# A change to a kernel

A Trainium2 kernel in raw Bass. Each change is traced through the code before it is run; then its result is given, and at the end why.

## The inputs

From the reference program:

~~~python
kernel_name = 'mk_recurrent_d1_jaxref_r8_e1f749'
~~~

The reference program's inputs, by name, type and shape:

~~~text
L0_attn_hidden_states: float32 [4, 256, 512]
L0_attn_in_proj_w: float32 [18560, 512]
L0_attn_conv_w: float32 [10240, 1, 4]
L0_attn_conv_b: float32 [10240]
L0_attn_dt_bias: float32 [128]
L0_attn_D: float32 [128]
L0_attn_norm_w: float32 [8192]
L0_attn_out_proj_w: float32 [512, 8192]
L0_ffn_gate_w: float32 [16, 512]
L0_ffn_u: float32 [896, 512]
L0_ffn_g: float32 [896, 512]
L0_ffn_d: float32 [512, 896]
~~~

## The kernel

This version passes the check below. Parts that the changes do not touch are left out, as marked.

~~~python
from contextlib import ExitStack
import numpy as np
import concourse.bass as bass
from concourse import mybir
ALU = mybir.AluOpType
ACT = mybir.ActivationFunctionType
F32 = mybir.dt.float32
F32R = mybir.dt.float32r
U32 = mybir.dt.uint32
P = 128
T = 1024
H = 512
KT = H // P
NH, HD = 128, 64
G = 8
GH = NH // G
NTT = T // P
NX = 10
NJ = 8
NE, FI = 16, 56
NF = NE * FI // P
LO = 32
EPS = 1e-5
RING = 4
# ... lines 25 to 27 left out
NCP = NX * 5 + 2 * NJ
C_DV, C_NW = NX * 5, NX * 5 + NJ
# ... lines 30 to 42 left out
def is_last(g, half):
    return isinstance(g, int) and g == G - 1 and half == 1
# ... lines 45 to 56 left out
    at = order_of(g, half).index(b) + d
# ... lines 58 to 60 left out
        before = (g, 0) if half == 1 else (-1, 1) if isinstance(g, int) and g == 0 else (g - 1, 1)
# ... lines 62 to 65 left out
        after = following(g, half)
# ... lines 67 to 90 left out
    before = (g, 0) if half == 1 else (-1, 1) if isinstance(g, int) and g == 0 else (g - 1, 1)
# ... lines 92 to 107 left out
def build(nc, hid, wstream, wdt, cparams, dtb, rw, consts, sel, out):
    with ExitStack() as ctx:
# ... lines 110 to 116 left out
        dt_scr = nc.dram_tensor("dt_scr", [P, G, 2, 2 * P // 2], F32).ap()
        gate_scr = nc.dram_tensor("gate_scr", [T // 2, H], F32).ap()
        xT_hi = sb("xT_hi", [P, KT, T], F32R)
        xT_lo = sb("xT_lo", [P, KT, T], F32R)
# ... lines 121 to 123 left out
        wo_hi = sb("wo_hi", [P, NJ, H], F32R)
        wo_lo = sb("wo_lo", [P, NJ, H], F32R)
        yT_hi = sb("yT_hi", [P, NJ, H], F32R)
        yT_lo = sb("yT_lo", [P, NJ, H], F32R)
        acc = sb("acc", [P, NTT, H])
# ... lines 129 to 131 left out
        part = sb("part", [P, 4, H])
        bc = sb("bc", [P, 2, H])
        gm = sb("gm", [P, 2, 2, 3 * P])
        conv = sb("conv", [P, 2, H])
        thx = sb("thx", [P, 2, H])
        thg = sb("thg", [P, 2, H])
        sq = sb("sq", [P, H])
        sqsum = sb("sqsum", [P, H])
        selr = sb("selr", [P, NF, P], F32R)
        rw2 = sb("rw2", [P, KT, 2 * NE], F32R)
        cst = sb("cst", [P, C_A])
        dtg = sb("dtg", [P, 2, 2, 4, GH])
        cpar = sb("cpar", [P, NCP])
        par = sb("par", [P, NCP])
        msq = sb("msq", [P, 4])
        rstd = sb("rstd", [P, 4])
        mhalf = sb("mhalf", [P, 4])
        st6 = sb("st6", [P, NTT, 6])
        mv2 = sb("mv2", [P, NTT, 2])
# ... lines 151 to 153 left out
        pj = [psum(f"pj{i}", [P, H]) for i in range(2)]
        pr = [psum(f"pr{i}", [P, H]) for i in range(4)]
        sc = psum("sc", [P, H])
        tb = psum("tb", [P, H])
        ob = pr[3]
# ... lines 159 to 165 stand in the diff
            msp ms rs o acc fin out outs""".split()
        S = {n: sem("s_" + n) for n in names}
        s_load = [sem(f"s_load{i}") for i in range(RING)]
        s_hid = [sem(f"s_hid{i}") for i in range(NTT)]
        s_gout = [sem(f"s_gout{i}") for i in range(4)]
        s_back = [sem(f"s_back{i}") for i in range(NTT)]
# ... lines 172 to 175 left out
        def at(g, half, per, k):
            if isinstance(g, int):
                return max(g * (2 * per) + half * per + k, 0) + 1
            return g * (2 * per) + (half * per + k + 1)
        def oindex(g, k):
            return g * NJ + (NF + k)
        def landed(g, c):
            return g * (16 * GSEQ // RING) + 16 * (c // RING + 1)
        def slot(g, half, b):
            n = index(g, half, b) if isinstance(g, int) else index(0, half, b)
            return n % RING
        def bank(g, half, b):
            n = index(g, half, b) if isinstance(g, int) else index(0, half, b)
# ... lines 189 to 208 left out
        dt_raw = conv[:, 0:2, :]
# ... lines 210 to 224 left out
        gate_t = [bc[:, 0, :], bc[:, 1, :], conv[:, 0, :], conv[:, 1, :]] + [part[:, t, :] for t in range(4)]
# ... lines 226 to 228 left out
        def _(sp):
            for i in range(NTT):
                nc.sync.dma_start(acc[:, i, :], hid[i * P:(i + 1) * P, :]).then_inc(s_hid[i], 16)
# ... lines 232 to 236 left out
            nc.sync.dma_start(wdt_raw, wdt).then_inc(S["pw"], 16)
            nc.sync.dma_start(dtb_t, dtb).then_inc(S["tail"], 16)
            nc.sync.dma_start(a_t, consts[:, C_A:C_A + NH]).then_inc(S["tail"], 16)
            nc.sync.dma_start(iota, consts[:, C_IOTA:C_IOTA + NE]).then_inc(S["tail"], 16)
            nc.sync.dma_start(selraw, sel).then_inc(S["tail"], 16)
            nc.sync.dma_start(cpar[:, :], cparams[0]).then_inc(S["cpar"], 16)
# ... lines 243 to 267 left out
            def load_piece(g, half, s, i):
                before = piece_before(g, half, s, i, RING)
                if before[0] == "o":
                    sp.wait_ge(S["ol"], oindex(before[1], before[3]) + 1)
                elif before[0] == "b":
                    sp.wait_ge(S["wl"], index(*before[1:]) + 1)
                elif FSEQ[before[1]][0] == "o":
                    sp.wait_ge(S["ol"], FSEQ[before[1]][2] + 1)
                else:
                    sp.wait_ge(S["wl"], FW.index(FSEQ[before[1]]) + 1)
# ... lines 278 to 283 left out
            def load_exponents(g, half, n):
                sp.wait_ge(S["y"], at(g, half, NJ, n - NDEC + 1))
# ... lines 286 to 289 left out
            def load_dt(g, half):
                sp.wait_ge(S["xdt"], at(g, half, NJ, -NJ))
                gs = slice(g, g + 1) if isinstance(g, int) else bass.ds(g, 1)
                sp.wait_ge(S["exp"], at(g, half, NJ, -NJ))
                src = dt_scr[:, gs, half, :].rearrange("p o x -> p (o x)")
                nc.sync.dma_start(dtg[:, half].rearrange("p k t h -> p (k t h)"), src).then_inc(s_dt[half], 16)
            def load_parameters(g):
                sp.wait_ge(S["cps"], 2 * g)
                nxt = cparams[bass.ds(g, 1)].rearrange("o p c -> (o p) c")
                nc.sync.dma_start(cpar[:, :], nxt).then_inc(S["cpar"], 16)
            def step(g, half, s):
                if s % 2 == 0 and has_pair(g, half, s + 2):
                    load_exponents(*pair(g, half, s + 2))
                for i in range(len(pieces(g, half, s))):
                    load_piece(g, half, s, i)
                if s % 2 == 0 and has_pair(g, half, s + 3):
                    load_exponents(*pair(g, half, s + 3))
                if isinstance(g, int):
                    return
                if s == 5 and half == 0:
                    load_parameters(g + 1)
                if s == 1 and half == 1:
                    load_dt(g + 1, 0)
                if s == 1 and half == 0:
                    load_dt(g, 1)
# ... lines 315 to 331 left out
            for i in range(4):
                sp.wait_ge(s_gout[i], 16)
            def back(i):
                if i < 4:
                    nc.sync.dma_start(gate_t[i], gate_scr[i * P:(i + 1) * P, :]).then_inc(s_back[i], 16)
                nc.sync.dma_start(hid_t[i], hid[i * P:(i + 1) * P, :]).then_inc(s_back[i], 16)
            sp.wait_ge(S["bcp"], at(G - 1, 1, 1, 1))
            sp.wait_ge(S["silu"], at(G - 1, 1, NX, NX))
            sp.wait_ge(S["wl"], index(G - 1, 1, LAST[-1]) + 1)
            sp.wait_ge(S["ol"], oindex(G - 1, NJ))
            for t in range(4):
                back(t)
            for t in range(4):
                sp.wait_ge(S["y"], at(G - 1, 1, NJ, 5 if t < 3 else 6))
                back(4 + t)
            for n, i in enumerate(FINISH):
# ... lines 348 to 355 stand in the diff
        @block.tensor
        def _(pe):
            for name in "bcp xt y msp o".split():
                nc.tensor.sem_inc(S[name], 1)
            def product(dst, hi_w, lo_w, hi_x, lo_x, first, last):
                nc.tensor.matmul(dst, hi_w, hi_x, start=first, stop=False)
                nc.tensor.matmul(dst, hi_w, lo_x, start=False, stop=False)
                return nc.tensor.matmul(dst, lo_w, hi_x, start=False, stop=last)
            def channels(dst, i, half):
                tok = slice(half * H, (half + 1) * H)
                for k in range(KT):
                    mm = product(dst, w_hi[:, i % RING, k, :], w_lo[:, i % RING, k, :],
                                 xT_hi[:, k, tok], xT_lo[:, k, tok], k == 0, k == KT - 1)
                mm.then_inc(S["pr"], 1)
            def turn_tile(i):
                pe.wait_ge(S["xn"], i + 1)
                if i >= 4:
                    pe.wait_ge(S["xT_lo"], i - 3)
                for k in range(KT):
                    mm = nc.tensor.transpose(tbank[i % 4][:, k * P:(k + 1) * P], acc[:, i, k * P:(k + 1) * P], ident)
                mm.then_inc(S["xn_T"], 1)
            def router():
                pe.wait_ge(S["rwl"], 1)
                pe.wait_ge(S["xT_lo"], NTT)
                for i in range(2):
                    tok = slice(i * H, (i + 1) * H)
                    for k in range(KT):
                        nc.tensor.matmul((ob, pr[2])[i][0:2 * NE, :], rw2[:, k, :], xT_hi[:, k, tok],
                                         start=k == 0, stop=False)
                        mm = nc.tensor.matmul((ob, pr[2])[i][0:NE, :], rw2[:, k, 0:NE], xT_lo[:, k, tok],
                                              start=False, stop=k == KT - 1)
                    mm.then_inc(S["rt_q"], 1)
            def router_turn():
                pe.wait_ge(S["rt_c"], 2)
                for i in range(NTT):
                    mm = nc.tensor.transpose(tb[:, i * 2 * NE:(i + 1) * 2 * NE],
                                             logit_rows[:, i // 4, (i % 4) * P:(i % 4 + 1) * P],
                                             ident[0:2 * NE, 0:2 * NE])
                mm.then_inc(S["rt_p"], 1)
            def steps_in():
                pe.wait_ge(S["wdt_lo"], 1)
                for i in range(2):
                    tok = slice(i * H, (i + 1) * H)
                    for k in range(KT):
                        mm = product((sc, pr[2])[i][:, :], wo_hi[:, 7, k * P:(k + 1) * P], wo_lo[:, 7, k * P:(k + 1) * P],
                                     xT_hi[:, k, tok], xT_lo[:, k, tok], k == 0, k == KT - 1)
                    mm.then_inc(S["pdt"], 1)
            def steps_turn():
                for i in range(2):
                    pe.wait_ge(S["dt_raw"], i + 1)
                    for t in range(4):
                        mm = nc.tensor.transpose((ob, sc)[i][:, t * P:(t + 1) * P], dt_raw[:, i, t * P:(t + 1) * P], ident)
                    mm.then_inc(S["dt_T"], 1)
            def expert_in(half, f, part):
                e, i = half * NF + f, 2 * f + part
                pe.wait_ge(S["wl"], half * 2 * NF + i + 1)
                if part == 0 and half == 0 and f == 0:
                    pe.wait_ge(S["xT_lo"], 4)
                if e >= 2:
                    pe.wait_ge(S["fau"], 2 * (e - 2) + 1 + part)
                channels(fbank[e % 2][part], half * 2 * NF + i, half)
# ... lines 417 to 419 left out
            def expert_weights(half, f):
                e = half * NF + f
# ... lines 422 to 426 left out
                nc.tensor.matmul(tb[:, :], selr[:, f, :], wT[half], start=True, stop=True).then_inc(S["fw"], 1)
            def experts_out(half, t):
                i = 4 * half + t
                if t == 0:
                    pe.wait_ge(S["flo"], NF * (half + 1))
                    pe.wait_ge(S["ol"], NF)
                    pe.wait_ge(S["cs_t"], 2)
                if i >= 2:
                    pe.wait_ge(S["fg"], i - 1)
# ... lines 436 to 441 stand in the diff
                for i in range(NTT):
                    mm = nc.tensor.matmul((sc[:, :], ob[:, :])[i // 4][:, (i % 4) * P:(i % 4 + 1) * P], dA[:, i, :],
                                          tri3[:, 0:P], start=True, stop=True)
                    if i % 4 == 3:
                        mm.then_inc(S["cs_p"], 1)
                for b in range(4):
                    both = pr[2][:, b * P:(b + 1) * P]
                    nc.tensor.matmul(both, dA[:, 2 * b, :], tri3[:, P:2 * P], start=True, stop=False)
                    mm = nc.tensor.matmul(both, dA[:, 2 * b + 1, :], tri3[:, 0:P], start=False, stop=True)
                mm.then_inc(S["cs_p"], 1)
            def cumulate_turn():
                pe.wait_ge(S["cs_c"], 2)
                for i in range(NTT):
                    mm = nc.tensor.transpose((sc[:, :], ob[:, :])[i // 4][:, (i % 4) * P:(i % 4 + 1) * P],
                                             cs_t[:, i // 2, 2 * (i % 2), :], ident)
                    if i % 4 == 3:
                        mm.then_inc(S["cs_T"], 1)
            def route():
                pe.wait_ge(S["rt_s"], 1)
                pe.wait_ge(S["dt_raw"], 2)
                for i in range(NTT):
                    mm = nc.tensor.transpose((tb[:, :], pr[2][:, :])[i // 4][0:NE, (i % 4) * P:(i % 4 + 1) * P],
                                             wr[:, i, :], ident)
                mm.then_inc(S["rt_T"], 1)
            def idle(columns):
                nc.tensor.matmul(pr[0][:, 0:columns], zeros[:, 0:P], zeros[:, 0:columns], start=True, stop=True)
            pe.wait_ge(S["zero"], 1)
            for i in range(3):
                idle(H)
            pe.wait_ge(S["consts"], 16)
# ... lines 472 to 520 left out
            def channel_block(g, half, b):
                pe.wait_ge(S["wl"], index(g, half, b) + 1)
                before = shifted(g, half, b, -2)
                if before is None:
                    pe.wait_ge(S["fau"], 2 * (2 * NF - 1) - 1 + b[1])
                elif before[2][0] == "g":
                    pe.wait_ge(S["sg"], at(before[0], before[1], NJ, before[2][1] + 1))
                else:
                    m = before[2][1]
                    pe.wait_ge(S["conv"], at(*of_half(before[0], before[1], m), 3 * NX, 3 * (m + 1)))
                tokens = half if b[0] == "g" else of_half(0, half, b[1])[1]
                channels(bank(g, half, b)[:, :], slot(g, half, b), tokens)
            def bc_products(g, half):
                pe.wait_ge(S["silu"], at(g, half, NX, 2))
                before = (g, 0) if half == 1 else (g - 1, 1)
                pe.wait_ge(S["acc"], at(*before, 4, 3))
                for b in range(2):
                    t0 = 2 * b * P
                    nc.tensor.matmul(pr[1 + b][:, 0:2 * P], bc[:, 0, t0:t0 + P], bc[:, 1, t0:t0 + 2 * P],
                                     start=True, stop=True)
                    mm = nc.tensor.matmul(pr[1 + b][:, 2 * P:3 * P], bc[:, 0, t0 + P:t0 + 2 * P],
                                          bc[:, 1, t0 + P:t0 + 2 * P], start=True, stop=True)
                mm.then_inc(S["bcp"], 1)
            def x_turn(g, half, j):
# ... lines 545 to 549 left out
                for t in range(4):
                    mm = nc.tensor.transpose(tb[:, t * P:(t + 1) * P], xc[:, j, t * P:(t + 1) * P], ident)
                mm.then_inc(S["xt"], 1)
            def scan(g, half, j):
# ... lines 554 to 558 left out
                elif j % 2 == 1:
                    pe.wait_ge(S["acc"], at(g, half, 4, 1 if j == 3 else 4))
                for b in range(2):
# ... lines 562 to 566 left out
                    for h in range(2):
                        hd = slice(h * HD, (h + 1) * HD)
                        mm = nc.tensor.matmul(yb[j][hd, c0 + P:c0 + 2 * P], xdt[:, j % 2, 2 * b + 1, hd],
                                              decay[:, j % NDEC, 2 * h + b, 2 * P:3 * P], start=False, stop=True)
                mm.then_inc(S["y"], 1)
            def square_sums(g, half):
                pe.wait_ge(S["sa"], at(g, half, NJ - 1, 0))
                pe.wait_ge(S["xdt"], at(g, half, NJ, 0 if isinstance(g, int) and g == G else 2))
                for t in range(4):
                    mm = nc.tensor.matmul(tb[:, t:t + 1], sqsum[:, t * P:(t + 1) * P], ones, start=True, stop=True)
                mm.then_inc(S["msp"], 1)
            def out_part(t, pairs):
                for k in pairs:
                    mm = product(pr[t][:, :], yT_hi[:, k, t * P:(t + 1) * P], yT_lo[:, k, t * P:(t + 1) * P],
                                 wo_hi[:, k, :], wo_lo[:, k, :], k == 0, k == NJ - 1)
                return mm
            def out_first(g, half, t):
# ... lines 584 to 587 left out
                pe.wait_ge(S["acc"], at(g, half, 4, t + 1))
                if t in (0, 3):
                    pe.wait_ge(S["u"], at(g, half, NJ, 4 if t == 0 else NJ))
                if t == 1 and not is_last(g, half):
                    pe.wait_ge(S["gm"], at(*following(g, half), 2, 2))
# ... lines 593 to 599 left out
            def out_of_step(g, half, s):
# ... lines 601 to 603 left out
                elif s == 0:
# ... lines 605 to 607 left out
            def step(g, half, s, with_out=True):
                mine = blocks(g, half, s)
                if mine[0][0] == "g":
                    channel_block(g, half, mine[0])
                    mine = mine[1:]
                if s == 1 and with_out:
                    square_sums(g, half)
                if mine:
                    channel_block(g, half, mine[0])
                if s == 5 and not is_last(g, half):
                    bc_products(*following(g, half))
                if s != 1 and has_pair(g, half, s + 1):
                    x_turn(*pair(g, half, s + 1))
                if s % 2 == 1 and has_pair(g, half, s):
                    scan(g, half, s - 1)
                    scan(g, half, s)
                if len(mine) > 1:
                    channel_block(g, half, mine[1])
                if with_out:
                    out_of_step(g, half, s)
                if s == 1:
                    x_turn(*pair(g, half, s + 1))
# ... lines 630 to 641 stand in the diff
                    step(g, 0, s)
                for s in range(NJ):
                    step(g, 1, s)
                for s in range(5):
                    step(g + 1, 0, s)
# ... lines 647 to 660 left out
        def _(act):
            for name in "tap tanh exp tg yhi sq".split():
                nc.scalar.sem_inc(S[name], 1)
            def turned(i):
                act.wait_ge(S["xn_T"], i + 1)
                nc.scalar.activation(xT_hi[:, :, i * P:(i + 1) * P],
                                     tbank[i % 4].rearrange("p (k t) -> p k t", k=KT), ACT.Copy
                                     ).then_inc(S["xT_hi"], 1)
            def split_first(s):
                kind, half, i = FSEQ[s]
                act.wait_ge(s_load[s % RING], 16 * (s // RING + 1))
                if kind == "o":
                    nc.scalar.activation(wo_hi[:, i, :], stg[:, s % RING, :], ACT.Copy).then_inc(S["oh"], 1)
                else:
                    n = half * 2 * NF + i if kind == "w" else WF + i
                    if n >= RING:
                        act.wait_ge(S["pr"], n - RING + 1)
                    nc.scalar.activation(w_dest(n, 0), stg[:, s % RING, :], ACT.Copy).then_inc(S["wh"], 1)
            def expert_tanh(e):
                act.wait_ge(S["pr"], 2 * e + 1)
                if e >= 2:
                    act.wait_ge(S["fau"], 2 * (e - 2) + 2)
                nc.scalar.activation(thx[:, e % 2, :], fbank[e % 2][0], ACT.Tanh, scale=0.5).then_inc(S["fth"], 1)
            def expert_hi(e):
                act.wait_ge(S["fh"], e + 1)
                if e == NF:
                    act.wait_ge(S["fo"], 4)
# ... lines 688 to 696 stand in the diff
                    split_first(FPOS[p])
            nc.scalar.dma_start(cst[:, :], consts[:, 0:C_A]).then_inc(S["consts"], 16)
            nc.scalar.dma_start(rw_raw, rw).then_inc(S["frl"], 16)
            for i in range(4):
                turned(i)
                split_first(i)
            act.wait_ge(S["frl"], 16)
            nc.scalar.activation(rw2[:, :, 0:NE], rw_raw3, ACT.Copy).then_inc(S["rwh"], 1)
# ... lines 705 to 715 left out
            act.wait_ge(S["pw"], 16)
            nc.scalar.activation(wo_hi[:, 7, :], wdt_raw, ACT.Copy).then_inc(S["wdt_hi"], 1)
            expert_tanh(2)
            split_first(FPOS[FSTEP[2][0]])
            for i in range(2):
                act.wait_ge(S["rt_q"], i + 1)
                nc.scalar.activation(logit_rows[:, i, :], (ob, pr[2])[i][0:2 * NE, :], ACT.Copy).then_inc(S["rt_c"], 1)
# ... lines 723 to 726 left out
            for i in range(2):
                act.wait_ge(S["pdt"], i + 1)
                nc.scalar.activation(dt_raw[:, i, :], (sc, pr[2])[i][:, :], ACT.Copy).then_inc(S["dt_raw"], 1)
# ... lines 730 to 732 left out
            act.wait_ge(S["wz"], 2)
            for i in range(2):
                src = (tb[0:NE, :], pr[2][0:NE, :])[i]
                nc.scalar.activation(wT[i][0:NE, :], src, ACT.Copy).then_inc(S["rt_hi"], 1)
# ... lines 737 to 739 left out
            nc.scalar.activation(tmp2, tmp1, ACT.Exp, scale=-1.0).then_inc(S["sp_e"], 1)
# ... lines 741 to 754 left out
            for i in range(3):
                act.wait_ge(S["cs_p"], i + 1)
                src = (sc[:, :], ob[:, :], pr[2][:, :])[i].rearrange("p (b l) -> p b l", b=4)
                if i < 2:
                    src = src.rearrange("p (b k) l -> p b k l", b=2)
                dst = (cs_t[:, 0:2, 0:3:2], cs_t[:, 2:4, 0:3:2], cs_t[:, :, 1])[i]
                nc.scalar.activation(dst, src, ACT.Copy).then_inc(S["cs_c"], 1)
# ... lines 762 to 771 left out
            def split(g, half, s, i):
# ... lines 773 to 775 left out
                if p[0] == "o":
# ... lines 777 to 779 left out
                    nc.scalar.activation(wo_hi[:, k, :], stg[:, c % RING, :], ACT.Copy,
                                         scale=par[:, C_NW + k:C_NW + k + 1]).then_inc(S["oh"], 1)
                else:
                    act.wait_ge(S["pr"], index(*p[1:]) - (RING - 1))
                    nc.scalar.activation(w_dest(slot(*p[1:]), 0), stg[:, c % RING, :], ACT.Copy).then_inc(S["wh"], 1)
            def tap(g, half, m):
                xg, xh = of_half(g, half, m)
                act.wait_ge(S["pr"], index(g, half, ("x", m)) + 1)
# ... lines 788 to 790 left out
                nc.scalar.activation(conv[:, m % 2, :], bank(g, half, ("x", m))[:, :], ACT.Identity,
                                     bias=par[:, 5 * m + 4:5 * m + 5], scale=par[:, 5 * m + 3:5 * m + 4]
                                     ).then_inc(S["tap"], 1)
            def x_tanh(g, half, m):
                act.wait_ge(S["conv"], at(g, half, 3 * NX, 3 * (m + 1)))
                act.wait_ge(S["silu"], at(g, half, NX, m - 1))
                nc.scalar.activation(thx[:, m % 2, :], conv[:, m % 2, :], ACT.Tanh).then_inc(S["tanh"], 1)
            def drops(g, half, n, late):
# ... lines 799 to 802 left out
                for h in range(2):
                    for b in range(2):
                        d = decay[:, n % NDEC, 2 * h + b, 2 * P if late else 0:3 * P if late else 2 * P]
                        ins = nc.scalar.activation(d, d, ACT.Relu, scale=-1.0,
# ... lines 807 to 809 left out
            def decays(g, half, n):
                act.wait_ge(S["drop"], g * (2 * NJ) + (half * NJ + n + 1))
                d = decay[:, n % NDEC]
                nc.scalar.activation(d, d, ACT.Exp, scale=-1.0).then_inc(S["exp"], 1)
            def gate_tanh(g, half, j):
                act.wait_ge(S["pr"], index(g, half, ("g", j)) + 1)
                act.wait_ge(S["yg"], at(g, half, NJ, j - 1))
                nc.scalar.activation(thg[:, j % 2, :], bank(g, half, ("g", j))[:, :], ACT.Tanh, scale=0.5
# ... lines 818 to 823 stand in the diff
                if j == 0:
                    act.wait_ge(S["msp"], at(g, half, 1, 0))
                else:
                    act.wait_ge(S["sa"], at(g, half, NJ - 1, j - 1))
                nc.scalar.activation(sqsum[:, :] if j == 0 else sq[:, :], xc[:, j, :], ACT.Square).then_inc(S["sq"], 1)
            def step(g, half, s, with_out=True):
# ... lines 830 to 839 left out
                elif s % 2 == 1 and has_pair(g, half, s + 2):
                    drops(*pair(g, half, s + 2), 0)
                before = (g, 0) if half == 1 else (g - 1, 1)
                if s == 0 and with_out:
                    done = [(*before, NJ - 2), (*before, NJ - 1)]
                elif s >= 2 and s % 2 == 0 and has_pair(g, half, s - 1):
                    done = [(g, half, s - 2), (g, half, s - 1)]
                else:
                    done = []
                if done:
                    y_hi(*done[0])
                    square(*done[0])
                    y_hi(*done[1])
# ... lines 853 to 864 left out
                if done:
                    square(*done[1])
# ... lines 867 to 869 left out
                    tap(g, half, b[1])
                while i < n:
                    split(g, half, s, i)
                    i += 1
                for b in mine[1:]:
# ... lines 875 to 883 stand in the diff
                for s in range(NJ):
                    step(g, 1, s)
                for s in range(5):
                    step(g + 1, 0, s)
            for s in range(5, NJ):
                step(G - 1, 0, s)
            for s in range(NJ):
                step(G - 1, 1, s)
# ... lines 892 to 897 stand in the diff
                nc.gpsimd.sem_inc(S[name], 1)
            nc.gpsimd.memset(zeros, 0.0).then_inc(S["zero"], 1)
            nc.gpsimd.memset(mhalf[:, :], -0.5).then_inc(S["xn_p"], 1)
            pool.wait_ge(S["xn_p"], 1)
            def deviation(i):
                pool.wait_ge(S["xn_v"], i + 1)
                nc.gpsimd.tensor_tensor(mv2[:, i, 1:2], mv2[:, i, 1:2], mhalf[:, 0:1], ALU.pow
                                        ).then_inc(S["xn_p"], 1)
# ... lines 906 to 912 left out
            for s, (kind, half, i) in enumerate(FSEQ):
                if s == RING:
                    for t in range(4, NTT):
                        deviation(t)
                    for i in range(2):
                        nc.gpsimd.memset(f32(wT[i]), 0.0).then_inc(S["wz"], 1)
                if kind == "o":
                    pool.wait_ge(S["oh"], i + 1)
                    nc.gpsimd.tensor_tensor(wo_lo[:, i, :], stg[:, s % RING, :], f32(wo_hi[:, i, :]), ALU.subtract
# ... lines 922 to 925 left out
                if s == 8:
                    pool.wait_ge(S["xn_T"], NTT)
                    nc.gpsimd.memset(acc[:, :, :], 0.0).then_inc(S["init"], 1)
# ... lines 929 to 933 left out
            def inverse_rms(g, half):
                pool.wait_ge(S["ms"], at(g, half, 1, 1))
                pool.wait_ge(S["acc"], at(g, half, 4, 4))
                nc.gpsimd.tensor_tensor(rstd[:, :], msq[:, :], mhalf[:, :], ALU.pow).then_inc(S["rs"], 1)
            def gated(g, half, j):
                pool.wait_ge(S["u"], at(g, half, NJ, j + 1))
                pool.wait_ge(S["sg"], at(g, half, NJ, j + 1))
                nc.gpsimd.tensor_tensor(xc[:, j, :], xc[:, j, :], thg[:, j % 2, :], ALU.mult).then_inc(S["yg"], 1)
            def add_square(g, half, j):
# ... lines 943 to 945 left out
                nc.gpsimd.tensor_tensor(sqsum[:, :], sqsum[:, :], sq[:, :], ALU.add).then_inc(S["sa"], 1)
            def step(g, half, s, with_out=True):
                before = (g, 0) if half == 1 else (g - 1, 1)
                n = len(pieces(g, half, s))
                if n:
                    split_low(g, half, s, 0)
                if with_out and s == 0:
                    add_square(*before, NJ - 2)
                if with_out and s == 2:
                    inverse_rms(*before)
                if s >= 4 and s % 2 == 0 and has_pair(g, half, s):
                    add_square(g, half, s - 2)
                for i in range(1, n):
                    split_low(g, half, s, i)
                if with_out and s == 0:
                    add_square(*before, NJ - 1)
                if s >= 2 and s % 2 == 0 and has_pair(g, half, s):
                    add_square(g, half, s - 1)
                if s % 2 == 1 and has_pair(g, half, s):
                    gated(g, half, s - 1)
                    gated(g, half, s)
# ... lines 967 to 976 left out
                    step(g + 1, 0, s)
            for s in range(4, NJ):
                step(G - 1, 0, s)
            for s in range(NJ):
                step(G - 1, 1, s)
# ... lines 982 to 987 stand in the diff
                nc.vector.sem_inc(S[name], 1)
            nc.vector.sem_inc(S["acc"], 4)
            def tile_stats(i):
                dve.wait_ge(s_hid[i], 16)
                nc.vector.bn_stats(st6[:, i, :], acc[:, i, :]).then_inc(S["xn_st"], 1)
                dve.wait_ge(S["xn_st"], 2 * i + 1)
                nc.vector.bn_aggr(mv2[:, i, :], st6[:, i, :]).then_inc(S["xn_st"], 1)
                dve.wait_ge(S["xn_st"], 2 * i + 2)
                nc.vector.tensor_scalar(mv2[:, i, 1:2], mv2[:, i, 1:2], EPS, None, ALU.add).then_inc(S["xn_v"], 1)
            def tile_normalize(i):
                dve.wait_ge(S["xn_p"], i + 2)
                nc.vector.tensor_scalar(acc[:, i, :], acc[:, i, :], mv2[:, i, 0:1], mv2[:, i, 1:2],
                                        ALU.subtract, ALU.mult).then_inc(S["xn"], 1)
            def tile_lo(i):
                dve.wait_ge(S["xT_hi"], i + 1)
                sl = slice(i * P, (i + 1) * P)
                nc.vector.tensor_tensor(xT_lo[:, :, sl], tbank[i % 4].rearrange("p (k t) -> p k t", k=KT),
                                        f32(xT_hi[:, :, sl]), ALU.subtract).then_inc(S["xT_lo"], 1)
            def expert_gated(e):
                dve.wait_ge(S["fth"], e + 1)
                nc.vector.scalar_tensor_tensor(out=thx[:, e % 2, :], in0=thx[:, e % 2, :], scalar=1.0,
                                               in1=fbank[e % 2][0], op0=ALU.add, op1=ALU.mult).then_inc(S["fau"], 1)
                dve.wait_ge(S["fau"], 2 * e + 1)
                dve.wait_ge(S["pr"], 2 * e + 2)
                if e == 6:
                    dve.wait_ge(S["rt_p"], 1)
                if e >= 8:
                    dve.wait_ge(S["fhi"], e - 7)
                    dve.wait_ge(S["flo"], e - 7)
                nc.vector.tensor_tensor(xc[:, e % 8, :], thx[:, e % 2, :], fbank[e % 2][1], ALU.mult
                                        ).then_inc(S["fau"], 1)
            def expert_weighted(e):
                dve.wait_ge(S["fw"], e + 1)
                dve.wait_ge(S["fau"], 2 * e + 2)
                nc.vector.scalar_tensor_tensor(out=xc[:, e % 8, :], in0=xc[:, e % 8, :], scalar=0.5,
                                               in1=tb[:, :], op0=ALU.mult, op1=ALU.mult).then_inc(S["fh"], 1)
            def expert_lo(e):
                dve.wait_ge(S["fhi"], e + 1)
                nc.vector.tensor_tensor(yT_lo[:, e % NF, :], xc[:, e % 8, :], f32(yT_hi[:, e % NF, :]),
                                        ALU.subtract).then_inc(S["flo"], 1)
            def gate_out(i):
                dve.wait_ge(S["fot"], i + 1)
# ... lines 1030 to 1039 stand in the diff
                dve.wait_ge(S["rt_p"], 1)
                nc.vector.tensor_copy(le, logits[:, :, 0]).then_inc(S["rt_x"], 1)
                dve.wait_ge(S["rt_x"], 1)
                nc.vector.tensor_tensor(le, logits[:, :, 1], le, ALU.add).then_inc(S["rt_x"], 1)
                dve.wait_ge(S["rt_x"], 2)
                for i in range(NTT):
                    nc.vector.max(mx8[:, i, :], le[:, i, :]).then_inc(S["rt_x"], 1)
                dve.wait_ge(S["rt_x"], 10)
                nc.vector.tensor_tensor(le, le, mx8[:, :, 0:1].to_broadcast([P, NTT, NE]), ALU.subtract
                                        ).then_inc(S["rt_d"], 1)
            def router_weights():
                dve.wait_ge(S["rt_e"], 1)
                for i in range(NTT):
                    nc.vector.max(mx8[:, i, :], le[:, i, :]).then_inc(S["rt_x"], 1)
                dve.wait_ge(S["rt_x"], 18)
                for i in range(NTT):
                    nc.vector.max_index(ix8[:, i, :].bitcast(U32), mx8[:, i, :], le[:, i, :]).then_inc(S["rt_x"], 1)
                nc.vector.tensor_tensor(den, mx8[:, :, 0], mx8[:, :, 1], ALU.add).then_inc(S["rt_x"], 1)
# ... lines 1058 to 1061 left out
                nc.vector.tensor_tensor(w2, mx8[:, :, 0:2], rden.unsqueeze(2).to_broadcast([P, NTT, 2]), ALU.mult
                                        ).then_inc(S["rt_x"], 1)
                dve.wait_ge(S["tail"], 16 * 4)
                dve.wait_ge(S["rt_x"], 30)
                for j, dst in enumerate((wr, wr1)):
                    nc.vector.tensor_tensor(dst, iota.unsqueeze(1).to_broadcast([P, NTT, NE]),
                                            ixf[:, :, j:j + 1].to_broadcast([P, NTT, NE]), ALU.is_equal
                                            ).then_inc(S["rt_x"], 1)
                for j, dst in enumerate((wr, wr1)):
# ... lines 1071 to 1074 left out
                nc.vector.tensor_tensor(wr, wr, wr1, ALU.add).then_inc(S["rt_s"], 1)
# ... lines 1076 to 1096 left out
            dve.wait_ge(S["wdt_hi"], 1)
            nc.vector.tensor_tensor(wo_lo[:, 7, :], wdt_raw, f32(wo_hi[:, 7, :]), ALU.subtract).then_inc(S["wdt_lo"], 1)
            dve.wait_ge(S["tail"], 16 * 4)
            nc.vector.tensor_copy(selr[:, :, :].rearrange("k f l -> k (f l)"), selraw).then_inc(S["selr"], 1)
            dve.wait_ge(S["cpar"], 16)
            nc.vector.tensor_scalar(par[:, 0:C_DV], cpar[:, 0:C_DV], 0.5, None, ALU.mult).then_inc(S["cps"], 1)
            nc.vector.tensor_copy(par[:, C_DV:NCP], cpar[:, C_DV:NCP]).then_inc(S["cps"], 1)
# ... lines 1104 to 1106 left out
            for i in range(2):
                dve.wait_ge(S["dt_T"], i + 1)
                nc.vector.tensor_tensor(dtall[:, 512 * i:512 * i + 512].rearrange("p (t h) -> p t h", t=4),
                                        (ob[:, :], sc[:, :])[i].rearrange("p (t h) -> p t h", t=4),
                                        dtb_t.unsqueeze(1).to_broadcast([P, 4, NH]), ALU.add).then_inc(S["z"], 1)
# ... lines 1112 to 1168 left out
            def conv_parameters(g):
# ... lines 1170 to 1172 left out
                nc.vector.tensor_scalar(par[:, 0:C_DV], cpar[:, 0:C_DV], 0.5, None, ALU.mult).then_inc(S["cps"], 1)
            def channel_parameters(g):
                dve.wait_ge(S["u"], at(g, 0, NJ, 0))
                dve.wait_ge(S["ol"], oindex(g, 0))
                nc.vector.tensor_copy(par[:, C_DV:NCP], cpar[:, C_DV:NCP]).then_inc(S["cps"], 1)
            def taps(g, half, m):
# ... lines 1179 to 1184 left out
                for n in (1, 2, 3):
                    if n > 1:
                        dve.wait_ge(S["conv"], at(xg, xh, 3 * NX, 3 * m + n - 1))
                    nc.vector.scalar_tensor_tensor(out=y[:, :, n:], in0=x[:, :, 0:256 - n],
                                                   scalar=par[:, 5 * m + 3 - n:5 * m + 4 - n], in1=y[:, :, n:],
                                                   op0=ALU.mult, op1=ALU.add).then_inc(S["conv"], 1)
            def x_silu(g, half, m):
                dve.wait_ge(S["tanh"], at(g, half, NX, m + 1))
                dve.wait_ge(S["conv"], at(g, half, 3 * NX, 3 * m + 3))
                if m < 2:
                    dst = bc[:, m, :]
                    dve.wait_ge(S["bcp"], at(g, half, 1, 0))
                else:
                    dst = xc[:, m - 2, :]
                    dve.wait_ge(S["sq"], at(g, half, NJ, m - 1 - NJ))
                    dve.wait_ge(S["ylo"], at(g, half, NJ, m - 1 - NJ))
                nc.vector.scalar_tensor_tensor(out=dst, in0=thx[:, m % 2, :], scalar=1.0, in1=conv[:, m % 2, :],
                                               op0=ALU.add, op1=ALU.mult).then_inc(S["silu"], 1)
            def mask_products(g, half):
                dve.wait_ge(S["bcp"], at(g, half, 1, 1))
                dve.wait_ge(S["w"], at(g, half, NJ, -NJ))
                for b in range(2):
                    nc.vector.tensor_tensor(gm[:, half, b, :], pr[1 + b][:, 0:3 * P], tri3, ALU.mult).then_inc(S["gm"], 1)
            def block_weights(g, half, n):
                dve.wait_ge(S["exp"], at(g, half, NJ, n + 1))
                if n == 0:
                    dve.wait_ge(S["gm"], at(g, half, 2, 2))
# ... lines 1212 to 1214 left out
            def x_times_dt(g, half, j):
# ... lines 1216 to 1219 left out
                dt = dtg[:, half, 0, :, 2 * j:2 * j + 2].unsqueeze(3).to_broadcast([P, 4, 2, HD])
                nc.vector.tensor_tensor(xdt[:, j % 2].rearrange("p t (h d) -> p t h d", h=2),
                                        tb[:, :].rearrange("p (t h d) -> p t h d", t=4, h=2), dt, ALU.mult
                                        ).then_inc(S["xdt"], 1)
            def gate_silu(g, half, j):
                dve.wait_ge(S["tg"], at(g, half, NJ, j + 1))
                nc.vector.scalar_tensor_tensor(out=thg[:, j % 2, :], in0=thg[:, j % 2, :], scalar=1.0,
                                               in1=bank(g, half, ("g", j))[:, :], op0=ALU.add, op1=ALU.mult
                                               ).then_inc(S["sg"], 1)
            def add_scan(g, half, j):
# ... lines 1230 to 1232 left out
                nc.vector.scalar_tensor_tensor(out=xc[:, j, :], in0=xc[:, j, :], scalar=par[:, C_DV + j:C_DV + j + 1],
                                               in1=yb[j][:, :], op0=ALU.mult, op1=ALU.add).then_inc(S["u"], 1)
            def y_lo(g, half, j):
                dve.wait_ge(S["yhi"], at(g, half, NJ, j + 1))
                nc.vector.tensor_tensor(yT_lo[:, j, :], xc[:, j, :], f32(yT_hi[:, j, :]), ALU.subtract
                                        ).then_inc(S["ylo"], 1)
            def split_out_lo(g, half, s):
                for i, p in enumerate(pieces(g, half, s)):
                    if p[0] == "o":
                        k, c = p[3], load_number(g, half, s, i)[1]
                        dve.wait_ge(S["oh"], oindex(g, k) + 1)
                        nc.vector.scalar_tensor_tensor(out=wo_lo[:, k, :], in0=stg[:, c % RING, :],
                                                       scalar=par[:, C_NW + k:C_NW + k + 1], in1=f32(wo_hi[:, k, :]),
                                                       op0=ALU.mult, op1=ALU.subtract).then_inc(S["ol"], 1)
            def mean_square(g, half):
                dve.wait_ge(S["msp"], at(g, half, 1, 1))
                dve.wait_ge(S["rs"], at(g, half, 1, 0))
                nc.vector.tensor_scalar(msq[:, :], tb[:, 0:4], 1.0 / (GH * HD), 4.0 * EPS, ALU.mult, ALU.add
                                        ).then_inc(S["ms"], 1)
            def add_output(g, half, t):
                dve.wait_ge(S["o"], at(g, half, NJ, 4 + t + 1))
                dve.wait_ge(S["rs"], at(g, half, 1, 1))
                nc.vector.scalar_tensor_tensor(out=acc[:, 4 * half + t, :], in0=pr[t][:, :], scalar=rstd[:, t:t + 1],
                                               in1=acc[:, 4 * half + t, :], op0=ALU.mult, op1=ALU.add
                                               ).then_inc(S["acc"], 1)
            def step(g, half, s, with_out=True):
                before = (g, 0) if half == 1 else (g - 1, 1)
                mine = [b[1] for b in blocks(g, half, s) if b[0] == "x"]
                if half == 0 and s == 0 and not (isinstance(g, int) and g == 0):
                    channel_parameters(g)
                if half == 1 and s == 4 and not isinstance(g, int):
# ... lines 1264 to 1274 left out
                if s == 5 and not is_last(g, half):
# ... lines 1276 to 1293 left out
                if not (isinstance(g, int) and g < 0):
# ... lines 1295 to 1304 left out
                    y_lo(*before, NJ - 1)
            def finish(n):
                i = FINISH[n]
                dve.wait_ge(s_back[i], 2 * 16 if i < 4 else 16)
                dve.wait_ge(S["acc"], at(G - 1, 0, 4, 4 + 4))
                nc.vector.scalar_tensor_tensor(out=acc[:, i, :], in0=acc[:, i, :], scalar=0.5, in1=gate_t[i],
# ... lines 1311 to 1330 stand in the diff
                step(g, 0, 7)
                for s in range(NJ):
                    step(g, 1, s)
                for s in range(7):
                    step(g + 1, 0, s)
            step(G - 1, 0, 7)
# ... lines 1337 to 1341 left out
            finish(2)
            finish(3)
            y_lo(G - 1, 1, NJ - 2)
            finish(4)
            y_lo(G - 1, 1, NJ - 1)
            finish(5)
# ... lines 1348 to 1355 stand in the diff
    a = {k.removeprefix("L0_"): np.asarray(v) for k, v in inputs.items()}
    x = a["attn_hidden_states"].reshape(T, H)
    def contraction_tiles(w):
        return w.T.reshape(KT, P, -1).transpose(1, 0, 2).reshape(P, -1)
    w = a["attn_in_proj_w"]
    inner, gw = NH * HD, GH * HD
# ... lines 1362 to 1365 left out
    fg, fu = a["ffn_g"].reshape(NF, P, H), a["ffn_u"].reshape(NF, P, H)
    fd = a["ffn_d"].T.reshape(NF, P, H)
# ... lines 1368 to 1373 left out
    for kind, _, i in FSEQ:
        if kind == "o":
            stream.append(fd[i])
        else:
            stream.append(contraction_tiles((fg, fu)[i % 2][i // 2]) if kind == "w" else block(-1, 1, ("x", i)))
    for half in [(-1, 1)] + [(g, half) for g in range(G) for half in range(2)]:
# ... lines 1380 to 1405 left out
~~~

## The check

Each version is built for the chip and then run in the instruction-level simulator with its race detector on. The run must end, and the outputs must be finite and agree with the reference within bounds. A version can fail by a data race, a semaphore race, a deadlock, NaN or inf, wrong values, a read of memory that it has not written, or a refusal by the build. The simulator fills memory that was never written with NaN and refuses most reads of bytes that still belong to an earlier tile. The race detector takes semaphore waits and drains, with what follows from them, as order. Queue order serves between TensorE's matmuls and transposes, except in the row-tile case below; on another engine it does not order a compute instruction's write after an earlier compute instruction's read, whatever the distance. It also counts as data races, when nothing orders them, two engines on one PSUM bank and 32-partition quadrant, reads included; two matmuls from different row tiles of one tiling mode into one bank and quadrant; and two Pool instructions in which different Q7 cores both read or both write the same 16 partitions, the cores being counted from each operand's start partition. A wait on an engine's compute instruction covers its earlier compute instructions. Most reads of SBUF or PSUM bytes last written under another tensor's name are refused, padding included.

## Change 1, to the kernel above

~~~diff
--- before.py
+++ after.py
@@ -159,7 +159,7 @@
         yb = [sc, tb, sc, pr[0], sc, pr[3], sc, pr[3]]
         fbank = [[pj[0][:, :], pj[1][:, :]], [pr[0][:, :], pr[1][:, :]]]
         tbank = [tb[:, :], sc[:, :], ob[:, :], pr[2][:, :]]
-        names = """zero wz consts pw tail cpar xn_st xn_v xn_p xn xn_T xT_hi xT_lo wdt_hi wdt_lo pdt dt_raw dt_T z
+        names = """hg outp zero wz consts pw tail cpar xn_st xn_v xn_p xn xn_T xT_hi xT_lo wdt_hi wdt_lo pdt dt_raw dt_T z
             sp_a sp_e sp_l dtv cs_p cs_c cs_T cs_t scr dt_scr init frl rwh rwl rt_q rt_c rt_p rt_d rt_e rt_x rt_s rt_T
             rt_hi rt_lo selr fp fw fth fau fh fhi flo fo fot fg
             wh wl oh ol pr cps tap conv tanh silu bcp gm drop exp w xt xdt y u tg sg yg yhi sq sa ylo
@@ -348,8 +348,11 @@
                 if i < 4:
                     sp.wait_ge(S["fin"], 2 * n + 2)
                     nc.sync.dma_start(out[i * P:(i + 1) * P, :], acc[:, i, :]).then_inc(S["outs"], 16)
-            for t in range(4):
-                sp.wait_ge(S["out"], 2 * t + 2)
+            for t in (0, 1, 2, 3):
+                if t % 2 == 0:
+                    sp.wait_ge(S["outp"], t // 2 + 1)
+                else:
+                    sp.wait_ge(S["out"], (4, 6)[t // 2])
                 i = 4 + t
                 nc.sync.dma_start(out[i * P:(i + 1) * P, :], acc[:, i, :]).then_inc(S["outs"], 16)
             sp.wait_ge(S["outs"], 16 * NTT)
@@ -436,6 +439,24 @@
                 for f in range(NF):
                     mm = product((sc[:, :], ob[:, :])[t % 2], yT_hi[:, f, t * P:(t + 1) * P], yT_lo[:, f, t * P:(t + 1) * P],
                                  wo_hi[:, f, :], wo_lo[:, f, :], f == 0, f == NF - 1)
+                mm.then_inc(S["fo"], 1)
+            def experts_first(t):
+                if t == 0:
+                    pe.wait_ge(S["flo"], NF + 3)
+                    pe.wait_ge(S["fau"], 4 * NF)
+                elif t == 3:
+                    pe.wait_ge(S["fg"], 4)
+                else:
+                    pe.wait_ge(S["gm"], at(0, 0, 2, 2))
+                for f in range(3):
+                    product(pr[t][:, :], yT_hi[:, f, t * P:(t + 1) * P], yT_lo[:, f, t * P:(t + 1) * P],
+                            wo_hi[:, f, :], wo_lo[:, f, :], f == 0, False)
+            def experts_last(t):
+                if t == 0:
+                    pe.wait_ge(S["flo"], 2 * NF)
+                for f in range(3, NF):
+                    mm = product(pr[t][:, :], yT_hi[:, f, t * P:(t + 1) * P], yT_lo[:, f, t * P:(t + 1) * P],
+                                 wo_hi[:, f, :], wo_lo[:, f, :], False, f == NF - 1)
                 mm.then_inc(S["fo"], 1)
             def cumulate():
                 pe.wait_ge(S["dtv"], CS)
@@ -630,12 +651,16 @@
             channel_block(-1, 1, ("x", 0))
             expert_weights(1, 6)
             channel_block(-1, 1, ("x", 1))
-            experts_out(1, 0)
-            for s in range(5, NJ):
+            channel_block(-1, 1, ("x", 2))
+            experts_first(0)
+            bc_products(0, 0)
+            experts_first(3)
+            for s in range(6, NJ):
                 step(-1, 1, s, False)
-                experts_out(1, s - 4)
+                experts_first(s - 5)
             for s in range(4):
                 step(0, 0, s, False)
+                experts_last(s)
             step(0, 0, 4, False)
             with nc.tensor.Fori(0, G - 1) as g:
                 for s in range(5, NJ):
@@ -688,9 +713,14 @@
                 nc.scalar.activation(yT_hi[:, e % NF, :], xc[:, e % 8, :], ACT.Copy).then_inc(S["fhi"], 1)
             def out_tanh(i):
                 act.wait_ge(S["fo"], i + 1)
-                if i >= 2:
-                    act.wait_ge(S["fg"], i - 1)
-                nc.scalar.activation(thg[:, i % 2, :], (sc[:, :], ob[:, :])[i % 2], ACT.Tanh, scale=0.5).then_inc(S["fot"], 1)
+                if i >= 4:
+                    act.wait_ge(s_gout[i - 4], 16)
+                    dst, src = part[:, i - 4, :], pr[i - 4][:, :]
+                else:
+                    if i >= 2:
+                        act.wait_ge(S["fg"], i - 1)
+                    dst, src = thg[:, i % 2, :], (sc[:, :], ob[:, :])[i % 2]
+                nc.scalar.activation(dst, src, ACT.Tanh, scale=0.5).then_inc(S["fot"], 1)
             def expert(e):
                 expert_tanh(e)
                 for p in FSTEP[e]:
@@ -818,6 +848,8 @@
                                      ).then_inc(S["tg"], 1)
             def y_hi(g, half, j):
                 act.wait_ge(S["yg"], at(g, half, NJ, j + 1))
+                if isinstance(g, int) and g == half == 0 and 3 <= j < NF:
+                    act.wait_ge(S["fo"], NTT)
                 act.wait_ge(S["o"], at(g, half, NJ, -4 if j < 4 else 0))
                 nc.scalar.activation(yT_hi[:, j, :], xc[:, j, :], ACT.Copy).then_inc(S["yhi"], 1)
             def square(g, half, j):
@@ -875,9 +907,10 @@
                     x_tanh(*of_half(g, half, b[1]), b[1])
             for s in range(4, NJ):
                 step(-1, 1, s, False)
-                out_tanh(s)
-            for s in range(5):
+            for s in range(4):
                 step(0, 0, s, False)
+                out_tanh(4 + s)
+            step(0, 0, 4, False)
             with nc.scalar.Fori(0, G - 1) as g:
                 for s in range(5, NJ):
                     step(g, 0, s)
@@ -892,6 +925,9 @@
             for j in (NJ - 2, NJ - 1):
                 y_hi(G - 1, 1, j)
                 square(G - 1, 1, j)
+            act.wait_ge(S["fg"], NTT)
+            for i in range(4, NTT):
+                nc.scalar.activation(gate_t[i], gate_t[i], ACT.Copy, scale=0.5).then_inc(S["hg"], 1)
         @block.gpsimd
         def _(pool):
             for name in "yg sa rs".split():
@@ -982,6 +1018,10 @@
             add_square(G - 1, 1, NJ - 2)
             add_square(G - 1, 1, NJ - 1)
             inverse_rms(G - 1, 1)
+            for t in (0, 2):
+                i = 4 + t
+                pool.wait_ge(S["out"], (1, 0, 3)[t])
+                nc.gpsimd.tensor_tensor(acc[:, i, :], gate_t[i], acc[:, i, :], ALU.add).then_inc(S["outp"], 1)
         @block.vector
         def _(dve):
             for name in "conv silu gm w xdt u sg ylo ms acc".split():
@@ -1030,10 +1070,9 @@
                 if i == 0:
                     dve.wait_ge(S["scr"], 2 * 16)
                     dve.wait_ge(S["cs_T"], 2)
-                if i >= 4:
-                    dve.wait_ge(s_gout[i % 4], 16)
-                nc.vector.scalar_tensor_tensor(out=part[:, i % 4, :], in0=thg[:, i % 2, :], scalar=1.0,
-                                               in1=(sc[:, :], ob[:, :])[i % 2], op0=ALU.add, op1=ALU.mult
+                src = part[:, i - 4, :] if i >= 4 else thg[:, i % 2, :]
+                bank = pr[i - 4][:, :] if i >= 4 else (sc[:, :], ob[:, :])[i % 2]
+                nc.vector.scalar_tensor_tensor(out=part[:, i % 4, :], in0=src, scalar=1.0, in1=bank, op0=ALU.add, op1=ALU.mult
                                                ).then_inc(S["fg"], 1)
             logits = tb[:, 0:NTT * 2 * NE].rearrange("p (t u e) -> p t u e", t=NTT, u=2)
             def router_exponents():
@@ -1311,20 +1350,23 @@
                                                op0=ALU.mult, op1=ALU.mult).then_inc(S["fin"], 1)
                 dve.wait_ge(S["fin"], 2 * n + 1)
                 nc.vector.tensor_tensor(acc[:, i, :], acc[:, i, :], hid_t[i], ALU.add).then_inc(S["fin"], 1)
-            def finish_last(t):
+            def gate_last(t):
                 i = 4 + t
                 dve.wait_ge(S["o"], at(G - 1, 1, NJ, 4 + t + 1))
-                dve.wait_ge(S["rs"], at(G - 1, 1, 1, 1))
+                if t == 0:
+                    dve.wait_ge(S["rs"], at(G - 1, 1, 1, 1))
+                    dve.wait_ge(S["hg"], 4)
                 nc.vector.scalar_tensor_tensor(out=gate_t[i], in0=pr[t][:, :], scalar=rstd[:, t:t + 1], in1=gate_t[i],
                                                op0=ALU.mult, op1=ALU.mult).then_inc(S["out"], 1)
-                dve.wait_ge(S["out"], 2 * t + 1)
-                nc.vector.scalar_tensor_tensor(out=acc[:, i, :], in0=gate_t[i], scalar=0.5, in1=acc[:, i, :],
-                                               op0=ALU.mult, op1=ALU.add).then_inc(S["out"], 1)
+            def add_last(t, done):
+                i = 4 + t
+                dve.wait_ge(S["out"], done)
+                nc.vector.tensor_tensor(acc[:, i, :], gate_t[i], acc[:, i, :], ALU.add).then_inc(S["out"], 1)
             for s in range(4, NJ):
                 step(-1, 1, s, False)
-                gate_out(s)
             for s in range(4):
                 step(0, 0, s, False)
+                gate_out(4 + s)
             for s in range(4, 7):
                 step(0, 0, s, False)
             with nc.vector.Fori(0, G - 1) as g:
@@ -1348,8 +1390,12 @@
             mean_square(G - 1, 1)
             finish(6)
             finish(7)
-            for t in range(4):
-                finish_last(t)
+            gate_last(0)
+            gate_last(1)
+            gate_last(2)
+            add_last(1, 2)
+            gate_last(3)
+            add_last(3, 5)
 def kernel(**inputs):
     import concourse.bacc as bacc
     from concourse.bass_utils import run_bass_kernel_spmd
~~~

### Trace

1. The hunks, in order.
 - Names: adds semaphores `hg` and `outp`.
 - SP tail: stores of tiles 4 and 6 wait on `outp`; tiles 5 and 7 wait on `out` at 4 and 6.
 - PE: adds `experts_first` and `experts_last`, which split the second-half expert outputs over banks `pr[0..3]`.
 - PE order: step 5 of (-1,1) is written out by hand, and `experts_last(s)` follows `step(0,0,s)`.
 - ACT `out_tanh`: for i >= 4 it reads `pr[i-4]` and writes `part[:, i-4]`.
 - ACT `y_hi`: adds a `fo` >= 8 wait for j 3..6 of (0,0).
 - ACT order: `out_tanh(4+s)` moves after `step(0,0,s)`.
 - ACT tail: scales `gate_t[4..7]` by 0.5 in place and increments `hg`.
 - Pool tail: adds tiles 4 and 6 and increments `outp`.
 - DVE `gate_out`: new sources and banks; the `s_gout` wait is removed.
 - DVE tail: `finish_last` is split into `gate_last` and `add_last`.

2. Is the new accumulation in `pr[0]` safe from the last expert? `fbank[1]` is `pr[0]`, `pr[1]`, used by odd experts, the last being e = 13. Each expert increments `fau` twice, so `pe.wait_ge(S["fau"], 4 * NF)` = 28 covers expert 13's last read. `flo` >= 10 covers yT tiles 0..2, and `experts_last(0)` waits `flo` >= 14 for tiles 3..6. `ob` is `pr[3]`, and `experts_first(3)` waits `fg` >= 4, after `gate_out(3)`'s read of `ob`. Each group runs with start True at f = 0 and stop at f = 6, and no other group is open in its bank. Closed.

3. Banks `pr[1]` and `pr[2]` hold `bc_products(0,0)` first. `experts_first(1)` and `(2)` wait `gm` at(0,0,2,2) = 3, which is the preset 1 plus both mask multiplies. Both reads are finished by then. Closed.

4. Later writers of these banks: `yb[3]` is `pr[0]`, written by scan 3 in PE step (0,0,3). `gate_out(4)` reads `pr[0]` after DVE step 0. The scan's operand `xdt` for j = 3 comes from DVE, whose printed order puts `gate_out(4)` early. The scan's waits are in left-out lines 554 to 558, so this rests on them. `bc_products(0,1)` waits `silu` at(0,1,10,2) = 13, a DVE instruction of a later step than the gates as far as the printed order tells. No fault is shown.

5. Can `part` be overwritten before its first gate reaches DRAM? `out_tanh(4)` waits `s_gout[0]` >= 16 before writing `part[:, 0]`, and `gate_out(4)` waits `fot` >= 5. The wait removed on DVE therefore reaches it through ACT. Closed.

6. yT reuse: `y_hi(0,0,3)` runs in ACT step 4, after `out_tanh(7)` has waited `fo` >= 8, and the added wait says the same. For j = 0..2, `yg` follows the scans, which PE issues after every `experts_first`. `y_lo` waits `yhi`. For `wo_hi`, the waits of the "o" splits are in left-out lines 777 to 779 and are not judged. Nothing printed fails.

7. The ACT tail, by hand. After `square(G-1,1,7)` come
 `act.wait_ge(S["fg"], NTT)` and
 `nc.scalar.activation(gate_t[i], gate_t[i], ACT.Copy, scale=0.5)` for i = 4..7.
 `gate_t[4..7]` is `part[:, 0..3]`. `fg` reaches 8 at `gate_out(7)`, in step (0,0,3), so at the tail this wait passes at once. It shows only that the gates have been written.

8. Who else reads `gate_t[4..7]`? `finish(n)` has `i = FINISH[n]` and
 `scalar_tensor_tensor(out=acc[:, i, :], in0=acc[:, i, :], scalar=0.5, in1=gate_t[i], ...)`, then adds `hid_t[i]`. FINISH is in left-out lines. SP's loop over it tests `if i < 4`, `finish` waits `2 * 16 if i < 4 else 16`, and the last stores send `acc[4..7]` without any other place that adds their hidden rows. So FINISH covers tiles 4..7 as well, eight entries for n = 0..7. Those reads need the unscaled gate, because `finish` multiplies by 0.5 itself.

9. Does anything put those reads before the ACT writes? DVE's printed tail is `finish(2)`, `finish(3)`, `y_lo(7,1,6)`, `finish(4)`, `y_lo(7,1,7)`, `finish(5)`, `mean_square`, `finish(6)`, `finish(7)`. Whatever FINISH's order, at least two of tiles 4..7 fall in n = 2..7.
 - ACT's last waits are `yg` and `o` in `y_hi`, `sa` in `square`, then `fg`.
 - `yg` for j = 7 comes from Pool after DVE's `u` for j = 7. No `add_scan` stands after `finish(2)` in the printed tail, so that increment precedes it.
 - `sa` comes from Pool after `sq`, ACT's own.
 - `o` at(7,1,8,0) belongs to the previous half's output.
 None follows `finish(2)` or any later finish. ACT never waits on `fin`.

10. Could the order hold the other way, scaling before the finish? `hg` is waited only in `gate_last(0)`, after `finish(7)`. `finish` waits `s_back`, `acc` and `fin` only. `y_lo(7,1,7)` waits `yhi` for j = 7, an ACT instruction issued before the scaling, so it orders nothing about it. DVE's reads of `part` and ACT's in-place writes are therefore open in both directions. The Trainium skill states that engines run in parallel and synchronize only through semaphores, and that unsynchronized access to the same memory is a hazard. If ACT gets there first, the earlier groups' sum is halved twice for those tokens.

11. The rest of the tail: `out` increments run gate 0 = 1, gate 1 = 2, gate 2 = 3, add 1 = 4, gate 3 = 5, add 3 = 6. Pool's waits are (1, 0, 3)[t] = 1 and 3; SP's are 4 and 6, and `outp` 1 and 2. The counts agree. Pool's operands are in SBUF, so legal, and its reads of `acc` after `finish` are covered by `out`, since DVE's gates come after `finish(7)`. Sound.

12. Weighing: the semaphore counts and the expert banks close as far as printed. The missing order between DVE's `finish` reads of `gate_t[4..7]` and ACT's halving of the same bytes exists on every schedule, and a detector that takes only waits and drains, with what follows from them, as order between engines should report it before any value is compared. Forecast: a data race on `part`.

Verdict before the run: it fails with a data race (chance of passing: 9 in 100).

### Result

The version failed with a data race.

~~~text
RaceCondition: Single-core race (core 0)
WRITE(part) without proper synchronization with prior op READ(part) which is DVE instruction #1626, but this WRITE is only synchronized with DVE instructions through #1623.
Prior Instruction I-7888 : DVE TensorScalarPtr wait:S[s_acc]>=65 out=[dt.float32@acc_set+2048:[[4096, 128], [1, 512]]] in=[dt.float32@acc_set+2048:[[4096, 128], [1, 512]], 0.5, dt.float32@part_set:[[2048, 128], [1, 512]]] op0=AluOpType.mult reverse0=False op1=AluOpType.mult reverse1=False apply_transpose=False is_tensor_scalar_addr=False is_scalar_tensor_tensor=True is_tensor_tensor_scan=False negate_second_output=False  update:S[s_fin]++1
Current Instruction I-5743 : ACT Activation wait:S[s_fg]>=8 out=[dt.float32@part_set:[[2048, 128], [1, 512]]] in=[dt.float32@part_set:[[2048, 128], [1, 512]], 0, 0.5, 0] func=ActivationFunctionType.Copy  update:S[s_hg]++1
~~~

## Trying a fix

Steps 8 to 10 found this. DVE #1626 is `finish` reading `part[:, 0]`, with `acc_set+2048` being tile 4; I-5743 halves it behind `s_fg` >= 8, covering DVE only through #1623. A repair must supply a wait on `fin` after the eighth `finish`: 16.

~~~diff
--- before.py
+++ after.py
@@ -926,5 +926,5 @@
                 y_hi(G - 1, 1, j)
                 square(G - 1, 1, j)
-            act.wait_ge(S["fg"], NTT)
+            act.wait_ge(S["fin"], 2 * NTT)
             for i in range(4, NTT):
                 nc.scalar.activation(gate_t[i], gate_t[i], ACT.Copy, scale=0.5).then_inc(S["hg"], 1)
~~~

Each `finish` increments `fin` twice, and `finish(7)` itself waits for 15, so 16 covers every read of the unscaled gates and all earlier DVE work, the `fg` increments included. No cycle appears: `hg` is first awaited in `gate_last(0)`, after `finish(7)`, and no printed wait of a `finish` needs the ACT tail. What remains is a fault in the tail hidden until now; the `out` and `outp` counts recount correctly, so passing is likely. Chance of passing: 92 in 100.

The patched version passed the check.

The run confirms the wait; the patched version was not run on a chip. It cures the fault; the first copy now waits for all eight finishes. The calls of `finish(0)` and `finish(1)` stand in left-out lines, so the count of 16 assumed them; the run ended, so `fin` does reach 16. "A repair must supply" 16 is too strong: 15, the multiply of `finish(7)`, already covers the last gate read. "behind `s_fg` >= 8, covering DVE only through #1623" is false: `fg` reaches 8 in `gate_out(7)`, before the loop, so the coverage through #1623 must come from other waits of ACT.

## Why change 1 failed

The deciding rule is the checker's: only waits and drains, with what follows from them, order one engine's write after another engine's read. A wait on the producer of a buffer says nothing about its readers. Before the change DVE applied the 0.5 itself, in `finish_last` after `finish(7)`.

A chip could be harmed as well. By the Trainium skill's big-picture page, engines are independent and synchronize only through semaphores.

The trace in hindsight. The trace's forecast was right. Steps 7 to 10 decided it, and they hold in what decides; step 7 places `gate_out(7)` in step (0,0,3), but it is called after that step, which changes nothing here.

Step 8 inferred the contents of FINISH from printed uses, its definition being left out; the message shows tile 4 being finished. Step 9 leaned on the printed tail, part of which is left out. Step 4 left the `pr[0]` reuse to the scan's unseen waits, and step 6 did not judge the "o" splits. The patched version leaves the expert-bank lines and the `out` counts as they were, and it passes, so for the checker this settles the doubts of steps 4 and 6 and the counts in step 11.

To carry over. When a scaling is moved to another engine as an in-place write, list every remaining reader of the unscaled buffer and check that a wait or a drain, directly or through what follows from it, orders the write after each of them; a wait on the producer does not cover the readers.
